# A change to a kernel

A Trainium2 kernel in raw Bass for eight cores. Each change is traced through the code before it is run; then its result is given, and at the end why.

## The inputs

From the reference program:

~~~python
kernel_name = 'mk_prb_d2_jaxref_r4_139f95'
~~~

The reference program's inputs, by name, type and shape, before any split over the cores:

~~~text
L0_attn_x: float32 [4, 1024, 256]
L0_attn_W_qkv: float32 [256, 768]
L0_attn_b_qkv: float32 [768]
L0_attn_W_out: float32 [256, 256]
L0_attn_b_out: float32 [256]
L0_ffn_Wq: float32 [256, 256]
L0_ffn_routers: float32 [255, 256]
L0_ffn_leaf_keys: float32 [256, 256]
L0_ffn_leaf_values: float32 [256, 256]
L0_ffn_Wout_w: float32 [256, 256]
L0_ffn_Wout_b: float32 [256]
L1_attn_W_kqv: float32 [256, 768]
L1_attn_b_kqv: float32 [768]
L1_attn_W_o: float32 [256, 256]
L1_attn_b_o: float32 [256]
L1_ffn_router_w: float32 [256, 8]
L1_ffn_gate_w: float32 [8, 256, 256]
L1_ffn_up_w: float32 [8, 256, 256]
L1_ffn_down_w: float32 [8, 256, 256]
L1_ffn_shared_gate_w: float32 [256, 512]
L1_ffn_shared_up_w: float32 [256, 512]
L1_ffn_shared_down_w: float32 [512, 256]
~~~

## The kernel

This version passes the check below. Parts that the changes do not touch are left out, as marked.

~~~python
from contextlib import ExitStack
import concourse.bass as bass
from concourse import mybir
F32 = mybir.dt.float32
BF16 = mybir.dt.bfloat16
F32R = mybir.dt.float32r
ACT = mybir.ActivationFunctionType
ALU = mybir.AluOpType
AX = mybir.AxisListType
P = 128
B, T, D = 4, 1024, 256
CORES = 8
PER_SEQ = CORES // B
TB = T // P
OWN = TB // PER_SEQ
C = OWN * P
KD = D // P
H, DK = 16, 16
NODE, DEPTH = 255, 8
E, ES = 8, 2
EA = E + ES
# ... lines 22 to 26 left out
G4 = 4
NG = H // G4
RUNS = [(3, 0, 0), (2, 0, 1), (1, 0, 2)]
PART_AT = ((0, 1, 2), (2, 1, 0))
ROWS = sum(n for n, _, _ in RUNS) * DK
MAXR = 3
TG = 8
GT = P // TG
Q4 = 4
UT = P // Q4
CH = 2
# ... lines 38 to 44 stand in the diff
ROWS_1 = ADDED + 3 * DK
PAIRS = G4 // 2
KQ_UNITS = [(0, 0), (2, 0), (0, 1), (1, 0), (3, 0), (1, 1)]
A_UNITS = [(p, s, i, part) for p in range(PAIRS) for i in range(OWN) for part in range((2 * (i + 1) * P + C - 1) // C) for s in range(2)]
NU = len(A_UNITS)
NQ = 2 * EA
# ... lines 51 to 60 left out
        self.eng, self.sem, self.n = eng, sem, 0
    def did(self, instruction):
        instruction.then_inc(self.sem, 1)
        self.n += 1
        self.eng.wait_ge(self.sem, self.n)
def spread(main, other):
    merged, k = [], 0
    for i, item in enumerate(main):
        merged += [item] * (item is not None)
        upto = len(other) * (i + 1) // len(main)
        merged += other[k:upto]
        k = upto
    return merged
# ... lines 74 to 78 left out
    order = []
    def of(kind, j, quads=False):
# ... lines 81 to 114 left out
    order = []
# ... lines 116 to 127 left out
def keys_order():
    order = [e for u in range(len(KQ_UNITS)) for e in [("KQ", 0, u)] + [("KS", 0, u - 1)] * (u > 0)]
    order += [("V", 0, 0), ("KS", 0, len(KQ_UNITS) - 1)]
    return order + [("V", 0, j) for j in range(1, TB)]
def find_max(g):
    order, of_pair = [], NU // PAIRS
    for u in range(NU):
        p, k = divmod(u, of_pair)
        order.append(("A", g, u))
        if k == 3 and p > 0:
            order.append(("NT", g, p - 1))
        if k == of_pair - 1:
            order.append(("N", g, p))
    return order + [("NT", g, PAIRS - 1)]
LEAD = 8
OUTPUT = [[("O1", 0, 0), ("O2", 0, 0)], [], [("O3", 0, 0)], [("O4", 0, n) for n in range(OWN)]]
LOAD = (45, 45, 36, 36, 25, 25, 15, 15)
def attention_order():
    steps = [(g, t) for g in range(NG) for t in range(TB)]
    maxima = [e for g in range(1, NG) for e in find_max(g)]
    per_group, at = len(maxima) // (NG - 1), LEAD
    order, end = [("S0", 0, 0), ("S1", 0, 0)] + [("YT", 0, j) for j in range(OWN)], []
    for k, (g, t) in enumerate(steps):
        upto = min(len(maxima), LEAD + per_group * g + per_group * sum(LOAD[:t + 1]) // sum(LOAD))
        found, at = maxima[at:upto], max(at, upto)
        cut = [len(found) * m // 4 for m in range(5)]
        main = [(e, *steps[k + 1]) for e in ("S0", "S1") if k + 1 < len(steps)] + [("PV", g, t)]
        to = order if g < NG - 1 else end
# ... lines 156 to 165 left out
def orders():
    first = range(CH)
    enter = lambda tiles: [(e, 0, j) for e in ("norm0", "turn0") for j in tiles]
    low = lambda tiles: [("low0", 0, j) for j in tiles]
# ... lines 170 to 178 left out
    rest = [e for i in range(OWN + 2, TB + 3) for event in slot(i)
            for e in [event] + [None] * (3 if i > TB and event[0] in ("ctx0", "clow0", "add0", "norm1", "turn1") else 0)]
    cut = rest.index(("low1", 0, OWN - 1)) + 7
    alone += rest[:cut] + [("logits", 0, 0)]
    beside = rest[cut:]
    experts, end = expert_order(), 5
    lead = find_max(1)[:LEAD]
    beside = spread(beside + keys_order() + find_max(0), experts[:-end]) + spread(lead, experts[-end:])
    return alone, beside, *attention_order()
ALONE, BESIDE, LAST, END = orders()
ORDER = ALONE + BESIDE + LAST + END
LAST_READ = {"turn0": "xlow_ready", "qk0": "qk_whole", "vg0": "tanh_done", "max0": "m0_maxed", "negT0": "nr0_ready",
# ... lines 191 to 197 left out
    bank, before, last = {}, {}, {}
    for part, ring in ((ALONE, BANKS_ALONE), (BESIDE, BANKS_BESIDE), (LAST, BANKS_LAST), (END, BANKS_END)):
        turn = 0
        for event in part:
# ... lines 202 to 209 left out
BANK, BANK_BEFORE = share_banks()
def build(nc, x, rows, w_qkv, b_qkv, w_out, b_out0, wq, routersT, leafT, woutT, wout_b, w_kqv, b_kqv, b_cols, w_o,
          b_o, router_w, w_gate, w_up, w_down, out):
    ctx = ExitStack()
    with ctx:
        def sb(name, shape, dt=F32):
            return ctx.enter_context(nc.sbuf_tensor(name, shape, dt))
        xs = sb("xs", [P, TB, D])
        w1_r = sb("w1_r", [P, 2, KD, 3 * D], F32R)
# ... lines 219 to 229 stand in the diff
        ident2 = sb("ident2", [P, 2, P], BF16)
        mask_q = sb("mask_q", [P, 2, P], BF16)
# ... lines 232 to 236 left out
        var = sb("var", [P, 2 * TB])
        rstd = sb("rstd", [P, 2 * TB])
# ... lines 239 to 245 stand in the diff
        ns = sb("ns", [P, G4, OWN, MAXR], BF16)
        rc = sb("rc", [P, NG, OWN, G4])
# ... lines 248 to 255 left out
        base = nc.sbuf_base
        arena = sb("arena", [P, AREA])
        free, pieces = [0], []
        def take(shape, dt=F32, rows=P):
            words = 1
            for n in shape:
                words *= n
            if dt == BF16:
                words //= 2
            pieces.append(nc.alloc_sbuf_tensor_at(f"piece{len(pieces)}", [rows, *shape], dt, offset=base + 4 * free[0]))
# ... lines 266 to 282 stand in the diff
        leaf = [take([D // 2, 2]) for _ in range(2)]
        xn = [take([D]) for _ in range(2)]
        experts_at = free[0]
# ... lines 286 to 293 stand in the diff
        ww = [take([2, KD, 3 * FF], F32R) for _ in range(WW)]
        raw = [take([KD, 3 * FF]) for _ in range(2)]
# ... lines 296 to 303 left out
        free[0] = staging_at
        wout_s, wo_s = (take([KD, D]) for _ in range(2))
        wq_s, rT_s, lT_s, wwT_s = (take([KD, D]) for _ in range(4))
        w0_s = take([KD, 3 * D])
        free[0] = end_at - KD * 3 * D
        w1_s = take([KD, 3 * D])
        free[0] = experts_at + (WW - 1) * 2 * KD * 3 * FF
        braw = take([5 * D], rows=1)
        blow = take([4 * D], F32R, rows=1)
        free[0] = hidden_at
        KS0.append(take([CH, Q4, H, UT], BF16))
# ... lines 315 to 322 stand in the diff
        cT = [take([2, C], F32R) for _ in range(KD)]
        YT = take([KD, C])
# ... lines 325 to 332 stand in the diff
        scr_own = nc.dram_tensor("scr_own", (2, TG, UT), BF16).ap()
# ... lines 334 to 336 left out
        rows_k0, rows_q0 = scr_own[0], scr_own[1]
# ... lines 338 to 349 stand in the diff
            "parts_stored0 parts_stored1 v_done v_evac lg_done lg_evac lshifted lprobs_ready cmb_ready cmbT_done cmbT_ready "
            "cmb_stored stack0 stack1 stack2 stack3 a_scored a_maxed ns_ready nsT_done nr_ready "
            "s_scored p_ready pv_done c_evac ctxT_done cn_done woT_done wohigh_ready wolow_ready "
            "wo_done wo_added "
            "cb0 cb1 gu_done th_ready gated hs_ready hf_ready hhigh_ready hlow_ready y_done "
            "y_evac yT_done y_added stored").split()}
        stack_0, stack = [s[f"stacked{j}"] for j in range(TB)], [s[f"stack{g}"] for g in range(NG)]
        raw_loaded, cb_loaded = [s["raw0"], s["raw1"]], [s["cb0"], s["cb1"]]
        v0_stored, v0_loaded = [s["v0_stored0"], s["v0_stored1"]], [s["v0_loaded0"], s["v0_loaded1"]]
        c0_stored, c0_loaded = [s["c0_stored0"], s["c0_stored1"]], [s["c0_loaded0"], s["c0_loaded1"]]
        def bank_reads(event):
            return [(s[LAST_READ[kind]], g * PER_GROUP.get(kind, 0) + n + 1) for kind, g, n in BANK_BEFORE.get(event, ())]
# ... lines 362 to 368 stand in the diff
            j, b = divmod(u, Q4)
# ... lines 370 to 372 left out
        def scores(stack_, p, s_, at, n):
            return stack_[HALF * s_:HALF * s_ + ROWS_1, p, at:at + n]
# ... lines 375 to 381 stand in the diff
        @block.sync
        def _(sp):
            xv = x.rearrange("(n p) d -> p n d", p=P)
            wv = lambda w: w.rearrange("(k p) n -> p k n", p=P)
            row = lambda a: a.rearrange("(o n) -> o n", o=1)
            def load_expert(e):
                if e >= 2:
                    sp.wait_ge(s["elow_done"], e - 1)
                for o, w in enumerate((w_gate, w_up, w_down)):
                    sp.dma_start(raw[e % 2][:, :, o * FF:(o + 1) * FF], wv(w[e])).then_inc(raw_loaded[e % 2], 16)
            def load_runs(dst, keys, part, sem):
                at = 0
# ... lines 394 to 414 stand in the diff
                    ch, side = divmod(n, 2)
# ... lines 416 to 421 stand in the diff
                    sp.wait_ge(s["partsq_stored"], 16 * (ch + 1))
                    sp.wait_ge(s["partsk_stored"], 16 * (ch + 1))
                    if ch == 1:
                        sp.wait_ge(s["low_done"], 2)
                    elif ch > 1:
                        sp.wait_ge(s["e0_scored"], Q4 * (LAST_IN_PLACE[n] + 1))
# ... lines 428 to 449 stand in the diff
                        sp.dma_start(dst, wv(src)).then_inc(s["w_loaded"], 16)
                elif kind == "wload":
                    load_expert(n)
                elif kind == "routeT":
                    sp.wait_ge(s["cmbT_ready"], 1)
                    sp.dma_start(scr_cmb, cT8).then_inc(s["cmb_stored"], 16)
                elif kind == "KS" and n % 3 == 2:
                    m = n // 3
# ... lines 458 to 463 stand in the diff
            sp.wait_ge(s["stored"], OWN * 16)
        @block.gpsimd
        def _(pool):
            G = nc.gpsimd
            step = Steps(pool, s["p_step"])
# ... lines 469 to 473 left out
            def power(at, n, count):
                pool.wait_ge(s["var_ready"], count)
                G.tensor_tensor(rstd[:, at:at + n], var[:, at:at + n], half[:, 0:n], ALU.pow).then_inc(s["rstd_ready"], 1)
# ... lines 477 to 488 stand in the diff
            for side in range(2):
                for tile, compare, fill, sign in ((mask_q, ALU.is_ge, NEG, 1), (mask_k, ALU.is_ge, NEG, -1), (ident2, ALU.not_equal, 1.0, 1)):
                    to = tile[HALF * side:HALF * (side + 1), :, :]
                    step.did(G.affine_select(out=to, in_=to, compare_op=compare, fill=fill, base=0,
# ... lines 493 to 503 stand in the diff
                pool.wait_ge(s["gate_ready"], j + 1)
                G.tensor_tensor(tree[0][:, 0:1], one[:, :], g[:, 0:1], ALU.subtract)
                step.did(G.tensor_tensor(tree[0][:, 1:2], one[:, :], g[:, 0:1], ALU.mult))
                for l in range(1, DEPTH):
# ... lines 508 to 515 left out
                    else:
# ... lines 517 to 525 stand in the diff
                    pool.wait_ge(s["ehigh_done"], n + 1)
                    G.tensor_tensor(ww[n % WW][:, 1, :, :], raw[n % 2], ww[n % WW][:, 0, :, :].bitcast(F32),
                                    ALU.subtract).then_inc(s["elow_done"], 1)
                elif kind == "M":
# ... lines 530 to 533 left out
                    else:
# ... lines 535 to 537 left out
                        G.tensor_tensor(h, h, cb[r % 2], ALU.mult).then_inc(s["hf_ready"], 1)
                elif kind == "X":
                    pool.wait_ge(s["hhigh_ready"], n + 1)
# ... lines 541 to 561 stand in the diff
        @block.vector
        def _(dve):
            V = nc.vector
            step = Steps(dve, s["d_step"])
            def low(to, whole, high):
                return V.tensor_tensor(to, whole, high.bitcast(F32), ALU.subtract)
            def variances(tile0, at, n):
                for j in range(n):
                    i = V.bn_stats(st[:, at + j, :], xs[:, tile0 + j, :])
                step.did(i)
                for j in range(n):
                    i = V.bn_aggr(mv[:, at + j, :], st[:, at + j, :])
                step.did(i)
# ... lines 575 to 584 stand in the diff
                step.did(V.tensor_scalar(to[0], nm_, -1.0, None, ALU.mult))
                step.did(V.scalar_tensor_tensor(rest, nm_, -1.0, to[0], ALU.mult, ALU.subtract))
                step.did(V.tensor_copy(to[1], rest))
                return V.tensor_tensor(to[2], rest, to[1], ALU.subtract)
# ... lines 589 to 605 left out
            for kind, g, n in ORDER:
                event = (kind, g, n)
                if kind == "stats0":
# ... lines 609 to 615 stand in the diff
                elif kind == "low0":
# ... lines 617 to 619 left out
                elif kind == "split0":
# ... lines 621 to 623 left out
                    whole = XF0[side].rearrange("p j c k t -> p (j c) (k t)")
                    step.did(V.tensor_tensor(whole, whole, to[0], ALU.subtract))
                    step.did(V.tensor_copy(to[1], whole))
                    V.tensor_tensor(to[2], whole, to[1], ALU.subtract).then_inc(s["split_ready"], 1)
# ... lines 628 to 645 stand in the diff
                    j, b = divmod(n, Q4)
                    dve.wait_ge(s["m0_scored"], n + 1)
                    V.tensor_reduce(nm0[:, :].rearrange("p (c b) -> p c b", b=Q4)[:, :, b], in_quads(PS[:, BANK[event], :]),
                                    AX.X, ALU.max).then_inc(s["m0_maxed"], 1)
                elif kind == "neg0":
# ... lines 651 to 662 stand in the diff
                        last = low(token_order(clT[n % 2][:, 1, k, :]), by_quarter(k), token_order(clT[n % 2][:, 0, k, :]))
# ... lines 664 to 668 left out
                elif kind == "add0":
                    dve.wait_ge(s["out_done"], n + 1)
                    V.tensor_tensor(xs[:, n, :], PS[:, BANK["out0", 0, n], 0:D], xs[:, n, :], ALU.add).then_inc(s["x2_done"], 1)
                elif kind == "stats1":
# ... lines 673 to 679 stand in the diff
                elif kind == "low1":
# ... lines 681 to 742 left out
        def _(act):
# ... lines 744 to 749 left out
            for kind, g, n in ORDER:
# ... lines 751 to 754 left out
                elif kind == "qk0":
                    ch, side = divmod(n, 2)
# ... lines 757 to 767 left out
                    act.wait_ge(s["qk_whole"], n + 1)
# ... lines 769 to 777 stand in the diff
                    A.copy(lw_r[:, 0, :, :], PS[:, 2:4, 0:D]).then_inc(s["high_done"], 1)
                elif kind == "weights0" and n == 3:
                    act.wait_ge(s["w_loaded"], 4 * 16)
# ... lines 781 to 783 left out
                elif kind == "vg0":
# ... lines 785 to 792 left out
                    A.activation(gates[:, 0:NODE], gates[:, 0:NODE], ACT.Copy, scale=0.5, bias=0.5).then_inc(s["gate_ready"], 1)
                elif kind == "negT0":
# ... lines 795 to 801 stand in the diff
                        act.wait_ge(s["c0_done"], j)
                    act.wait_ge(s["e0_scored"], n + 1)
                    A.activation(PT0[b], in_quads(PS[:, BANK[event], :]), ACT.Exp, scale=SCALE).then_inc(s["e0_ready"], 1)
# ... lines 805 to 815 stand in the diff
                        act.wait_ge(s["out_done"], n - 1)
# ... lines 817 to 859 left out
                        spread_weights(r + 2)
                elif kind == "YE":
                    act.wait_ge(s["y_done"], NQ)
                    A.copy(YT, PS[:, ACC:ACC + KD, :]).then_inc(s["y_evac"], 1)
                elif kind == "KQ":
                    blk, half_ = KQ_UNITS[n]
                    act.wait_ge(s["kq_done"], n + 1)
                    if n == 0:
                        act.wait_ge(s["x2_done"], TB)
# ... lines 869 to 901 left out
        def _(pe):
# ... lines 903 to 914 left out
            for kind, g, n in ORDER:
# ... lines 916 to 940 left out
                elif kind == "vg0":
# ... lines 942 to 948 left out
                    three(PS[:, BANK[event], D:2 * D], lambda a, k: tile[:, a, k, :], lambda z, k: rq_r[:, z, k, :],
# ... lines 950 to 956 stand in the diff
                    last.then_inc(s["m0_scored"], 1)
                elif kind == "negT0":
# ... lines 959 to 965 stand in the diff
                    if b == 0:
                        pe.wait_ge(s["nr0_ready"], j + 1)
                    if n == 0:
                        pe.wait_ge(s["pick_ready"], 1)
# ... lines 970 to 976 stand in the diff
                    pe.wait_ge(v0_loaded[n % 2], 16 * (n // 2 + 1))
# ... lines 978 to 1045 left out
                          lambda z, k: w1_r[:, z, k, 2 * D:3 * D], False).then_inc(s["v_done"], 1)
                elif kind == "A":
                    p, side, i, part = A_UNITS[n]
                    w = a_width(i, part)
                    if n == 0:
                        pe.wait_ge(stack[g], 16 * 12)
# ... lines 1052 to 1058 stand in the diff
                    last.then_inc(s["a_scored"], 1)
                elif kind == "NT":
                    pe.wait_ge(s["ns_ready"], g * PAIRS + n + 1)
# ... lines 1062 to 1066 left out
                elif kind in ("S0", "S1"):
                    p, q0 = int(kind[1]), n // 2 * P
                    if n == 0:
                        pe.wait_ge(s["nr_ready"], g * PAIRS + p + 1)
                        if g == 0 and p == 0:
                            pe.wait_ge(s["hs_ready"], NQ)
                            pe.wait_ge(s["y_evac"], 1)
                    if 2 * (g * TB + n) + p >= 2:
# ... lines 1075 to 1081 stand in the diff
                            last = masked_tile(PS[:, 2 * p + side, 0:P], side, mask_k, which)
                    last.then_inc(s["s_scored"], 1)
                elif kind == "PV":
                    q0 = n // 2 * P
# ... lines 1086 to 1159 left out
    whole = np.empty((B, OWN, PER_SEQ, P, D), np.float32)
# ... lines 1161 to 1164 left out
~~~

## The check

Each version is built for the chip and then run in the instruction-level simulator with its race detector on. The run must end, and the outputs must be finite and agree with the reference within bounds. A version can fail by a data race, a semaphore race, a deadlock, NaN or inf, wrong values, a read of memory that it has not written, or a refusal by the build. The simulator fills memory that was never written with NaN and refuses most reads of bytes that still belong to an earlier tile.

## Change 1, to the kernel above

~~~diff
--- before.py
+++ after.py
@@ -38,7 +38,7 @@
 NCH = TB // CH
 CT_ = CH * P
 ROWS_0 = ROWS + TG
-MX0, MX = 64, GT * MAXR
+MX = GT * MAXR
 HALF = P // 2
 ADDED = MAXR + OWN
 RUNS_Q, RUNS_K = ((0, 2), (2, 1)), ((0, 1), (1, 2))
@@ -219,11 +219,10 @@
         wo_r = sb("wo_r", [P, 2, KD, D], F32R)
         rw_r = sb("rw_r", [P, 2, KD, E], F32R)
         rw_s = sb("rw_s", [P, KD, E])
-        pick_at = nc.sbuf_base
-        pick = sb("pick", [P, GT, P], BF16)[MX0:MX0 + MX, :, :]
-        bias_r = nc.alloc_sbuf_tensor_at("bias_r", [2, 4 * D], F32R, offset=pick_at)
+        pick = sb("pick", [P, GT], BF16)
+        bias_r = sb("bias_r", [P, 4 * D], F32R)
         BV0, BOUT, BV, BO = 0, D, 2 * D, 3 * D
-        ones_r = sb("ones_r", [2, P], F32R)
+        ones_r = sb("ones_r", [P, P], F32R)
         bcols = sb("bcols", [P, 4 * KD])
         ident = sb("ident", [P, P])
         identb = sb("identb", [P, P], BF16)
@@ -239,7 +238,7 @@
         xb = sb("xb", [P, 2, 2, KD, C], F32R)
         nm0 = sb("nm0", [P, GT])
         nr0 = sb("nr0", [P, GT])
-        ns0 = sb("ns0", [P, GT, MAXR], BF16)
+        ns0 = sb("ns0", [P, P], BF16)
         nmp = sb("nmp", [P, G4, OWN, 2])
         nm = sb("nm", [P, G4, OWN])
         nmr = sb("nmr", [P, G4, OWN])
@@ -266,17 +265,23 @@
             free[0] += (words + 7) // 8 * 8
             assert free[0] <= AREA, free[0]
             return pieces[-1][(slice(None),) * (1 + len(shape))]
+        def twice(shape):
+            at, both = free[0], []
+            for dt in (F32, F32R):
+                free[0] = at
+                both.append([take(shape, dt) for _ in range(2)])
+            return both
         w0_r = take([2, KD, 3 * D], F32R)
         rq_r, wout_r, lw_r = (take([2, KD, D], F32R) for _ in range(3))
         KS0, QS0 = [take([CH, Q4, H, UT], BF16)], [take([CH, Q4, H, UT], BF16)]
         XF0 = [take([CH, Q4, KD, UT]) for _ in range(2)]
         parts0 = [take([CH, Q4, 3, KD, UT], BF16) for _ in range(2)]
         V0 = [take([GT, 32]) for _ in range(2)]
-        nrT = [take([P], BF16)[MX0:MX0 + MX, :] for _ in range(2)]
+        nrT = [take([P], BF16) for _ in range(2)]
         Vt = [take([H, DK]) for _ in range(2)]
         PT0 = [take([Q4, P]) for _ in range(Q4)]
         CA0 = take([H, P // Q4])
-        cS = take([Q4, 2, KD, P // Q4])
+        cS = take([Q4, KD + 1, P // Q4])
         clT = [take([2, 4, P], F32R) for _ in range(2)]
         gates = take([D])
         tree = [take([2 ** l]) for l in range(1, DEPTH)]
@@ -286,8 +291,8 @@
         free[0] = 0
         partsK = take([KD, 2, T], F32R)
         partsQ = take([KD, 2, C], F32R)
-        KS = [take([PAIRS, T], F32R) for _ in range(2)]
-        QS = [take([PAIRS, C], F32R) for _ in range(2)]
+        KS, KSr = twice([PAIRS, T])
+        QS, QSr = twice([PAIRS, C])
         vaug = take([TB, H, 32])
         assert free[0] <= experts_at
         free[0] = experts_at
@@ -315,8 +320,10 @@
         QS0.append(take([CH, Q4, H, UT], BF16))
         assert free[0] <= end_at - KD * 3 * D
         free[0] = experts_at
-        KS += [take([PAIRS, T], F32R) for _ in range(2)]
-        QS += [take([PAIRS, C], F32R) for _ in range(2)]
+        for whole, view, shape in ((KS, KSr, [PAIRS, T]), (QS, QSr, [PAIRS, C])):
+            more, more_r = twice(shape)
+            whole += more
+            view += more_r
         PT = [take([G4, C]) for _ in range(2)]
         ctxN = take([OWN, D])
         CA = take([C])
@@ -325,8 +332,8 @@
         assert free[0] <= end_at
         PS = ctx.enter_context(nc.psum_tensor("PS", [P, 8, C], F32))
         scr_qk0 = nc.dram_tensor("scr_qk0", (NCH, 2, CH, Q4, 3, DK, H // KD, KD, UT), BF16).ap()
-        scr_v0 = nc.dram_tensor("scr_v0", (TB, H, TG, GT, DK), F32).ap()
-        scr_c0 = nc.dram_tensor("scr_c0", (TB, Q4, 2 * KD, DK // KD, H, P // Q4), F32).ap()
+        scr_v0 = nc.dram_tensor("scr_v0", (2, H, TG, GT, 2 * DK), F32).ap()
+        scr_c0 = nc.dram_tensor("scr_c0", (TB, Q4, KD + 1, DK // KD, H, P // Q4), F32).ap()
         scr_k = nc.dram_tensor("scr_k", (KD, 2, DK, H // KD, T), F32).ap()
         scr_q = nc.dram_tensor("scr_q", (KD, 2, DK, H // KD, C), F32).ap()
         scr_cmb = nc.dram_tensor("scr_cmb", (E, C), F32).ap()
@@ -338,12 +345,13 @@
         rows_k1 = flat_rows[2 * K0:2 * K0 + K1].rearrange("(r t) -> r t", t=T)
         rows_q1 = flat_rows[2 * K0 + K1:2 * K0 + K1 + (MAXR + OWN) * C].rearrange("(r t) -> r t", t=C)
         s = {name: ctx.enter_context(nc.semaphore(name)) for name in (
-            "folds_loaded bcols_loaded x_loaded others_loaded w0_loaded w_loaded own_stored const_done pick_ready fold_done high_done low_done "
+            "folds_loaded bcols_loaded x0_loaded x1_loaded others_loaded w0_loaded wv_loaded w_loaded own_stored "
+            "own_loaded rows_copied1 rows_copied2 const_done zeros_ready pick_ready fold_done high_done low_done "
             "rest_done brow_loaded bsum_ready blow_ready bias_ready consts_ready ones_ready raw0 raw1 ehigh_done elow_done "
             "d_step p_step "
             "var_ready rstd_ready xn_ready xT_done xhigh_ready xlow_ready qk_done qk_whole qk_evac split_ready "
             "partsq_stored partsk_stored stacked0 stacked1 stacked2 stacked3 stacked4 stacked5 stacked6 stacked7 proj_done v0_ready tanh_done gate_ready "
-            "v0_stored0 v0_stored1 v0_loaded0 v0_loaded1 leaf_ready m0_scored m0_maxed n0_ready n0T_done nr0_ready "
+            "ones_stored0 ones_stored1 v0_stored0 v0_stored1 v0_loaded0 v0_loaded1 leaf_ready m0_scored m0_maxed n0_ready n0T_done nr0_ready "
             "e0_scored e0_ready c0_done c0_evac c0_stored0 c0_stored1 c0_loaded0 c0_loaded1 "
             "cx_ready cxhigh_ready cxlow_ready lT_done lhigh_ready llow_ready out_done x2_done "
             "aug_ready ln_ready lnT_done bhigh_ready blow_ready1 kq_done kq_evac parts_ready "
@@ -362,7 +370,7 @@
         def buffer0(j):
             return 1 if j // CH == 1 else 0
         LAST_IN_PLACE = {j: max((b for b in range(j) if (buffer0(b), b % CH) == (buffer0(j), j % CH)), default=None) for j in range(TB)}
-        STACK_DMAS = [2 * len(RUNS) + 2 * (LAST_IN_PLACE[j] is None) for j in range(TB)]
+        STACK_DMAS = 2 * len(RUNS)
         def tokens(j, n=P):
             return slice(j % OWN * P, j % OWN * P + n)
         def quad_columns(stack_, rows_, u, c):
@@ -375,7 +383,7 @@
         in_tiles = lambda a: a.rearrange("p (s t) -> p s t", t=P)
         in_blocks = lambda a: a.rearrange("p (k t) -> p k t", k=KD)
         token_order = lambda a: a.rearrange("p (t c b) -> p c t b", c=Q4, b=Q4)
-        by_quarter = lambda k: cS[:, :, 0, k, :].rearrange("p c (t b) -> p c t b", b=Q4)
+        by_quarter = lambda k: cS[:, :, k, :].rearrange("p c (t b) -> p c t b", b=Q4)
         output = lambda j, k: PS[:, OUT_BANK + j // 2, j % 2 * D:(j % 2 + 1) * D] if k == 0 else PS[:, j, 0:D]
         in_quads = lambda a: a.rearrange("p (c t) -> p c t", c=Q4)
         block = ctx.enter_context(nc.Block())
@@ -394,21 +402,25 @@
                 for n, q_part, k_part in RUNS:
                     sp.dma_start(dst[at * DK:(at + n) * DK, :, :], part(k_part if keys else q_part, n)).then_inc(sem, 16)
                     at += n
-            def load_rows(j):
-                for dst, src in ((QS0[buffer0(j)], rows_q0), (KS0[buffer0(j)], rows_k0)):
-                    to = dst[ROWS:ROWS_0, j % CH, :, :, :].rearrange("p c h t -> p (c h) t")
-                    sp.dma_start(to, src.unsqueeze(1).to_broadcast([TG, Q4 * H, UT])).then_inc(stack_0[j], 16)
-            sp.dma_start(xs[:, 0:OWN, :], xv[:, 0:OWN, :]).then_inc(s["x_loaded"], 16)
-            sp.dma_start(w0_s, wv(w_qkv)).then_inc(s["w0_loaded"], 16)
+            def copy_rows(j, sem):
+                for stack_ in (QS0, KS0):
+                    place, first = (stack_[b][ROWS:ROWS_0, k, :, :, :].rearrange("p c h t -> p (c h t)")
+                                    for b, k in ((buffer0(j), j % CH), (0, 0)))
+                    sp.dma_start(place, first).then_inc(sem, 16)
+            sp.dma_start(xs[:, 0:CH, :], xv[:, 0:CH, :]).then_inc(s["x0_loaded"], 16)
+            sp.dma_start(w0_s[:, :, 0:2 * D], wv(w_qkv)[:, :, 0:2 * D]).then_inc(s["w0_loaded"], 16)
             sp.dma_start(bcols[:, :], b_cols).then_inc(s["bcols_loaded"], 16)
+            sp.dma_start(w0_s[:, :, 2 * D:3 * D], wv(w_qkv)[:, :, 2 * D:3 * D]).then_inc(s["wv_loaded"], 16)
+            sp.dma_start(xs[:, CH:OWN, :], xv[:, CH:OWN, :]).then_inc(s["x1_loaded"], 16)
+            for dst, src in ((wq_s, wq), (rT_s, routersT), (lT_s, leafT), (wwT_s, woutT)):
+                sp.dma_start(dst, wv(src)).then_inc(s["folds_loaded"], 16)
             for o, src in ((BV0, row(b_qkv)[:, 2 * D:3 * D]), (BOUT, row(b_out0)), (4 * D, row(wout_b)),
                            (BV, row(b_kqv)[:, 2 * D:3 * D]), (BO, row(b_o))):
                 sp.dma_start(braw[:, o:o + D], src).then_inc(s["brow_loaded"], 16)
-            for dst, src in ((wq_s, wq), (rT_s, routersT), (lT_s, leafT), (wwT_s, woutT)):
-                sp.dma_start(dst, wv(src)).then_inc(s["folds_loaded"], 16)
             sp.wait_ge(s["own_stored"], 2 * 16)
-            for j in range(CH):
-                load_rows(j)
+            for stack_, src in ((QS0, rows_q0), (KS0, rows_k0)):
+                to = stack_[0][ROWS:ROWS_0, 0, :, :, :].rearrange("p c h t -> p (c h) t")
+                sp.dma_start(to, src.unsqueeze(1).to_broadcast([TG, Q4 * H, UT])).then_inc(s["own_loaded"], 16)
             sp.dma_start(xs[:, OWN:TB, :], xv[:, OWN:TB, :]).then_inc(s["others_loaded"], 16)
             for kind, g, n in ORDER:
                 if kind == "split0":
@@ -416,6 +428,11 @@
                     sp.wait_ge(s["split_ready"], n + 1)
                     sp.dma_start(scr_qk0[ch, side].rearrange("j c a d h b t -> (d h) (j c a) (b t)"),
                                  parts0[side].rearrange("p j c a b t -> p (j c a) (b t)")).then_inc(s[("partsq_stored", "partsk_stored")[side]], 16)
+                    if n == 1:
+                        sp.wait_ge(s["ones_ready"], 2)
+                        for m in range(2):
+                            sp.dma_start(scr_v0[m].rearrange("g t c d -> (g t) (c d)"),
+                                         V0[m].rearrange("p c d -> p (c d)")).then_inc(s[f"ones_stored{m}"], 16)
                 elif kind == "stack0":
                     ch, j = divmod(n, CH)
                     buf = buffer0(n)
@@ -428,22 +445,30 @@
                     for dst, side in ((KS0[buf], 1), (QS0[buf], 0)):
                         part = lambda p, k: scr_qk0[ch, side, j, :, p:p + k].rearrange("c a d h b t -> (a d) c (h b t)")
                         load_runs(dst[:, j, :, :, :].rearrange("p c h t -> p c (h t)"), side == 1, part, stack_0[n])
-                    if ch > 0 and LAST_IN_PLACE[n] is None:
-                        load_rows(n)
+                    if n == 0:
+                        sp.wait_ge(s["own_loaded"], 2 * 16)
+                        copy_rows(1, s["rows_copied1"])
+                    elif n == 1:
+                        sp.wait_ge(s["low_done"], 2)
+                        for to in range(CH, 2 * CH):
+                            copy_rows(to, s["rows_copied2"])
                 elif kind == "vg0":
                     sp.wait_ge(s["v0_ready"], n + 1)
-                    sp.dma_start(scr_v0[n].rearrange("g t c d -> (t c) g d"), Vt[n % 2]).then_inc(v0_stored[n % 2], 16)
+                    if n < 2:
+                        sp.wait_ge(s[f"ones_stored{n}"], 16)
+                    else:
+                        sp.wait_ge(v0_loaded[n % 2], 16 * (n // 2))
+                    sp.dma_start(scr_v0[n % 2, :, :, :, 0:DK].rearrange("g t c d -> (t c) g d"), Vt[n % 2]).then_inc(v0_stored[n % 2], 16)
                 elif kind == "vload0":
-                    sp.wait_ge(s["ones_ready"], 2)
                     sp.wait_ge(v0_stored[n % 2], 16 * (n // 2 + 1))
                     if n >= 2:
                         sp.wait_ge(s["c0_done"], n - 1)
-                    sp.dma_start(V0[n % 2][:, :, 0:DK], scr_v0[n].rearrange("g t c d -> (g t) c d")).then_inc(v0_loaded[n % 2], 16)
+                    sp.dma_start(V0[n % 2].rearrange("p c d -> p (c d)"), scr_v0[n % 2].rearrange("g t c d -> (g t) (c d)")).then_inc(v0_loaded[n % 2], 16)
                 elif kind == "cload0":
-                    sp.wait_ge(c0_stored[n % 2], 16 * (n // 2 + 1))
+                    sp.wait_ge(c0_stored[n % 2], Q4 * 16 * (n // 2 + 1))
                     if n >= 1:
                         sp.wait_ge(s["cxlow_ready"], n)
-                    sp.dma_start(cS.rearrange("p c s b t -> p (c s b) t"),
+                    sp.dma_start(cS.rearrange("p c q t -> p (c q) t"),
                                  scr_c0[n].rearrange("c q d h t -> (d h) (c q) t")).then_inc(c0_loaded[n % 2], 16)
                 elif kind == "wload0":
                     for dst, src in ((wout_s, w_out), (w1_s, w_kqv), (wo_s, w_o), (rw_s[:, :, :], router_w)):
@@ -458,6 +483,21 @@
                     sp.wait_ge(s["parts_ready"], n + 1)
                     for scr, parts in ((scr_k, partsK), (scr_q, partsQ)):
                         sp.dma_start(scr[m].rearrange("a d h t -> (d h) a t"), parts[:, m, :, :].bitcast(F32)).then_inc(s[f"parts_stored{m}"], 16)
+                elif kind == "KS" and n in (3, 4) or kind == "YE":
+                    for g_ in {3: (0,), 4: (1,), 0: (2, 3)}[n]:
+                        sp.wait_ge(s[f"parts_stored{g_ // 2}"], 2 * 16)
+                        if g_ >= 2:
+                            sp.wait_ge(s["y_done"], NQ)
+                        for side in range(2):
+                            h0 = g_ % 2 * G4 + side
+                            for dst, scr, runs in ((KS[g_], scr_k, RUNS_K), (QS[g_], scr_q, RUNS_Q)):
+                                for at, n_parts in runs:
+                                    to = HALF * side + ADDED + at * DK
+                                    sp.dma_start(dst[to:to + n_parts * DK, :, :],
+                                                 scr[g_ // 2, 0:n_parts, :, h0:h0 + G4 - 1:2, :].rearrange("a d p t -> (a d) p t")).then_inc(stack[g_], 16)
+                            for dst, src, w in ((KS[g_], rows_k1, T), (QS[g_], rows_q1, C)):
+                                sp.dma_start(dst[HALF * side:HALF * side + ADDED, :, :],
+                                             src.unsqueeze(1).to_broadcast([ADDED, PAIRS, w])).then_inc(stack[g_], 16)
                 elif kind == "O4" and n >= OWN:
                     sp.wait_ge(s["wo_added"], n + 1)
                     sp.dma_start(out.rearrange("(n p) d -> p n d", p=P)[:, n - OWN, :], xs[:, n - OWN, :]).then_inc(s["stored"], 16)
@@ -477,12 +517,14 @@
             step.did(G.memset(ident[:, :], 0.0))
             step.did(G.affine_select(out=ident[:, :], in_=ident[:, :], compare_op=ALU.not_equal, fill=1.0,
                                      base=0, pattern=[[-1, P]], channel_multiplier=1))
-            G.tensor_scalar(ones_r[:, :], ident[0:2, :], 0.0, 1.0, ALU.mult, ALU.add).then_inc(s["consts_ready"], 1)
-            power(0, OWN, 1)
+            G.tensor_scalar(ones_r[:, :], ident[:, :], 0.0, 1.0, ALU.mult, ALU.add).then_inc(s["consts_ready"], 1)
+            G.memset(bias_r[:, :].bitcast(F32), 0.0).then_inc(s["zeros_ready"], 1)
+            power(0, CH, 1)
             pool.wait_ge(s["blow_ready"], 1)
             G.dma_start(bias_r[1:2, :], blow.bitcast(F32)).then_inc(s["bias_ready"], 16)
             for i in range(2):
-                G.memset(V0[i][:, :, DK:32], 1.0).then_inc(s["ones_ready"], 1)
+                G.memset(V0[i], 1.0).then_inc(s["ones_ready"], 1)
+            power(CH, CH, 2)
             step.did(G.memset(mask_q[:, :, :], 0.0))
             step.did(G.memset(mask_k[:, :, :], 0.0))
             step.did(G.memset(ident2[:, :, :], 0.0))
@@ -493,11 +535,11 @@
                                              pattern=[[sign * HALF, 2], [-sign, P]], channel_multiplier=sign))
             G.tensor_scalar(identb[:, :], ident[:, :], 1.0, None, ALU.mult).then_inc(s["const_done"], 1)
             pool.wait_ge(s["const_done"], 1)
-            step.did(G.memset(pick, 1.0))
-            step.did(G.affine_select(out=pick, in_=pick, compare_op=ALU.is_ge, fill=0.0,
-                                     base=0, pattern=[[-MAXR, GT], [0, P]], channel_multiplier=1))
-            G.affine_select(out=pick, in_=pick, compare_op=ALU.is_ge, fill=0.0,
-                            base=MAXR - 1, pattern=[[MAXR, GT], [0, P]], channel_multiplier=-1).then_inc(s["pick_ready"], 1)
+            step.did(G.memset(pick[:, :], 1.0))
+            step.did(G.affine_select(out=pick[:, :], in_=pick[:, :], compare_op=ALU.is_ge, fill=0.0,
+                                     base=0, pattern=[[-MAXR, GT]], channel_multiplier=1))
+            G.affine_select(out=pick[:, :], in_=pick[:, :], compare_op=ALU.is_ge, fill=0.0,
+                            base=MAXR - 1, pattern=[[MAXR, GT]], channel_multiplier=-1).then_inc(s["pick_ready"], 1)
             pool.wait_ge(s["pick_ready"], 1)
             def grow_tree(j):
                 g = gates
@@ -517,9 +559,9 @@
                         i.then_inc(s["leaf_ready"], 1)
             for kind, g, n in ORDER:
                 if kind == "stats0":
-                    power(OWN, OWN, 2)
+                    power(OWN, OWN, 3)
                 elif kind == "stats1":
-                    power(TB + n, 1, 3 + n)
+                    power(TB + n, 1, 4 + n)
                 elif kind == "tree0":
                     grow_tree(n)
                 elif kind == "WL" and n < WW:
@@ -541,21 +583,6 @@
                     pool.wait_ge(s["hf_ready"], n + 1)
                     G.tensor_tensor(HR[n % NHR][:, 1, :], HS[n % NHS], HR[n % NHR][:, 0, :].bitcast(F32),
                                     ALU.subtract).then_inc(s["hlow_ready"], 1)
-                elif kind == "V" and n in (1, 3) or kind == "YE":
-                    for g_ in {1: (0,), 3: (1,), 0: (2, 3)}[n]:
-                        pool.wait_ge(s[f"parts_stored{g_ // 2}"], 2 * 16)
-                        if g_ >= 2:
-                            pool.wait_ge(s["y_done"], NQ)
-                        for side in range(2):
-                            h0 = g_ % 2 * G4 + side
-                            for dst, scr, runs in ((KS[g_], scr_k, RUNS_K), (QS[g_], scr_q, RUNS_Q)):
-                                for at, n_parts in runs:
-                                    to = HALF * side + ADDED + at * DK
-                                    G.dma_start(dst[to:to + n_parts * DK, :, :],
-                                                 scr[g_ // 2, 0:n_parts, :, h0:h0 + G4 - 1:2, :].rearrange("a d p t -> (a d) p t")).then_inc(stack[g_], 16)
-                            for dst, src, w in ((KS[g_], rows_k1, T), (QS[g_], rows_q1, C)):
-                                G.dma_start(dst[HALF * side:HALF * side + ADDED, :, :],
-                                             src.unsqueeze(1).to_broadcast([ADDED, PAIRS, w])).then_inc(stack[g_], 16)
                 elif kind == "KQ" and n == 0:
                     pool.wait_ge(s["x2_done"], TB)
                     G.memset(vaug[:, :, :, DK:32], 1.0).then_inc(s["aug_ready"], 1)
@@ -575,10 +602,9 @@
                 V.tensor_scalar(var[:, at:at + n], mv[:, at:at + n, 1], EPS, None, ALU.add).then_inc(s["var_ready"], 1)
             V.memset(nmp[:, :, :, :], LOWEST)
             V.memset(rep8[:, :, :], -1.0)
-            dve.wait_ge(s["x_loaded"], 16)
-            variances(0, 0, OWN)
-            dve.wait_ge(s["brow_loaded"], 5 * 16)
-            V.tensor_tensor(braw[:, BOUT:BOUT + D], braw[:, BOUT:BOUT + D], braw[:, 4 * D:5 * D], ALU.add).then_inc(s["bsum_ready"], 1)
+            V.memset(ns0[:, :], 0.0)
+            dve.wait_ge(s["x0_loaded"], 16)
+            variances(0, 0, CH)
             def normed(to, j, at):
                 return V.tensor_scalar(to, xs[:, j, :], mv[:, at:at + 1, 0], rstd[:, at:at + 1], ALU.subtract, ALU.mult)
             def negated_parts(nm_, rest, to):
@@ -609,7 +635,7 @@
                     dve.wait_ge(s["others_loaded"], 16)
                     variances(OWN, OWN, OWN)
                 elif kind == "norm0":
-                    dve.wait_ge(s["rstd_ready"], 1 + n // OWN)
+                    dve.wait_ge(s["rstd_ready"], 1 + min(n // CH, 2))
                     if n >= 2:
                         dve.wait_ge(s["xT_done"], n - 1)
                     normed(xn[n % 2], n, n).then_inc(s["xn_ready"], 1)
@@ -628,18 +654,23 @@
                 elif kind == "weights0" and n == 0:
                     dve.wait_ge(s["high_done"], 1)
                     low(w0_r[:, 1, :, 0:2 * D], w0_s[:, :, 0:2 * D], w0_r[:, 0, :, 0:2 * D]).then_inc(s["low_done"], 1)
+                    dve.wait_ge(s["x1_loaded"], 16)
+                    variances(CH, CH, CH)
                 elif kind == "weights0" and n == 1:
+                    dve.wait_ge(s["brow_loaded"], 5 * 16)
+                    V.tensor_tensor(braw[:, BOUT:BOUT + D], braw[:, BOUT:BOUT + D], braw[:, 4 * D:5 * D], ALU.add).then_inc(s["bsum_ready"], 1)
                     dve.wait_ge(s["high_done"], 2)
+                    low(w0_r[:, 1, :, 2 * D:3 * D], w0_s[:, :, 2 * D:3 * D], w0_r[:, 0, :, 2 * D:3 * D])
+                    dve.wait_ge(s["high_done"], 3)
                     low(blow, braw[:, 0:4 * D], bias_r[0:1, :]).then_inc(s["blow_ready"], 1)
-                    low(w0_r[:, 1, :, 2 * D:3 * D], w0_s[:, :, 2 * D:3 * D], w0_r[:, 0, :, 2 * D:3 * D])
                 elif kind == "weights0" and n == 2:
-                    dve.wait_ge(s["high_done"], 3)
+                    dve.wait_ge(s["high_done"], 4)
                     low(rq_r[:, 1, :, :], PS[:, 0:2, 0:D], rq_r[:, 0, :, :])
                     low(lw_r[:, 1, :, :], PS[:, 2:4, 0:D], lw_r[:, 0, :, :]).then_inc(s["low_done"], 1)
                 elif kind == "weights0":
                     for m, (r, w) in enumerate(((wout_r, wout_s), (w1_r[:, :, :, :], w1_s), (wo_r[:, :, :, :], wo_s),
                                                 (rw_r[:, :, :, :], rw_s[:, :, :]))):
-                        dve.wait_ge(s["high_done"], m + 4)
+                        dve.wait_ge(s["high_done"], m + 5)
                         last = low(r[:, 1, :, :], w, r[:, 0, :, :])
                     last.then_inc(s["rest_done"], 1)
                 elif kind == "max0":
@@ -651,12 +682,13 @@
                     dve.wait_ge(s["m0_maxed"], Q4 * (n + 1))
                     if n >= 1:
                         dve.wait_ge(s["n0T_done"], n)
-                    negated_parts(nm0[:, :], nr0[:, :], [ns0[:, :, p] for p in range(MAXR)]).then_inc(s["n0_ready"], 1)
+                    negated_parts(nm0[:, :], nr0[:, :], [ns0[:, 0:MX].rearrange("p (g r) -> p g r", r=MAXR)[:, :, p] for p in range(MAXR)]).then_inc(s["n0_ready"], 1)
                 elif kind == "ctx0":
                     c_ = cS
                     dve.wait_ge(c0_loaded[n % 2], 16 * (n // 2 + 1))
-                    step.did(V.reciprocal(c_[:, :, 1, :, :], c_[:, :, 1, :, :]))
-                    V.tensor_tensor(c_[:, :, 0, :, :], c_[:, :, 0, :, :], c_[:, :, 1, :, :], ALU.mult).then_inc(s["cx_ready"], 1)
+                    step.did(V.reciprocal(c_[:, :, KD, :], c_[:, :, KD, :]))
+                    V.tensor_tensor(c_[:, :, 0:KD, :], c_[:, :, 0:KD, :], c_[:, :, KD, :].unsqueeze(2).to_broadcast([P, Q4, KD, P // Q4]),
+                                    ALU.mult).then_inc(s["cx_ready"], 1)
                 elif kind == "clow0":
                     dve.wait_ge(s["cxhigh_ready"], n + 1)
                     for k in range(KD):
@@ -673,7 +705,7 @@
                     dve.wait_ge(s["x2_done"], n + 1)
                     variances(n, TB + n, 1)
                 elif kind == "norm1":
-                    dve.wait_ge(s["rstd_ready"], 3 + n)
+                    dve.wait_ge(s["rstd_ready"], 4 + n)
                     if n >= 2:
                         dve.wait_ge(s["lnT_done"], n - 1)
                     normed(xn2[n % 2], n, TB + n).then_inc(s["ln_ready"], 1)
@@ -769,9 +801,11 @@
                     A.copy(parts0[side][:, :, :, PART_AT[side][0], :, :].rearrange("p j c k t -> p (j c) (k t)"),
                            XF0[side].rearrange("p j c k t -> p (j c) (k t)")).then_inc(s["qk_evac"], 1)
                 elif kind == "weights0" and n == 1:
+                    act.wait_ge(s["wv_loaded"], 16)
+                    A.copy(w0_r[:, 0, :, 2 * D:3 * D], w0_s[:, :, 2 * D:3 * D]).then_inc(s["high_done"], 1)
                     act.wait_ge(s["bsum_ready"], 1)
-                    A.copy(bias_r[0:1, :], braw[:, 0:4 * D])
-                    A.copy(w0_r[:, 0, :, 2 * D:3 * D], w0_s[:, :, 2 * D:3 * D]).then_inc(s["high_done"], 1)
+                    act.wait_ge(s["zeros_ready"], 1)
+                    A.copy(bias_r[0:1, :], braw[:, 0:4 * D]).then_inc(s["high_done"], 1)
                 elif kind == "weights0" and n == 2:
                     act.wait_ge(s["fold_done"], 1)
                     A.copy(rq_r[:, 0, :, :], PS[:, 0:2, 0:D])
@@ -795,7 +829,7 @@
                     act.wait_ge(s["n0T_done"], n + 1)
                     if n >= 2:
                         act.wait_ge(s["e0_scored"], Q4 * (n - 1))
-                    A.copy(nrT[n % 2], PS[MX0:MX0 + MX, BANK[event], 0:P]).then_inc(s["nr0_ready"], 1)
+                    A.copy(nrT[n % 2], PS[:, BANK[event], 0:P]).then_inc(s["nr0_ready"], 1)
                 elif kind == "exp0":
                     j, b = divmod(n, Q4)
                     if j >= 1:
@@ -805,11 +839,13 @@
                 elif kind == "pv0":
                     act.wait_ge(s["c0_done"], n + 1)
                     if n >= 1:
-                        act.wait_ge(c0_stored[(n - 1) % 2], 16 * ((n - 1) // 2 + 1))
+                        act.wait_ge(c0_stored[(n - 1) % 2], Q4 * 16 * ((n - 1) // 2 + 1))
                     A.copy(CA0.rearrange("p h (t b) -> p b h t", b=Q4),
                            PS[:, BANK[event], :].rearrange("p (b h t) -> p b h t", b=Q4, h=H)).then_inc(s["c0_evac"], 1)
                     act.wait_ge(s["c0_evac"], n + 1)
-                    act.dma_start(scr_c0[n].rearrange("c q d h t -> (c q d) (h t)"), CA0.rearrange("p h t -> p (h t)")).then_inc(c0_stored[n % 2], 16)
+                    for c in range(Q4):
+                        act.dma_start(scr_c0[n, c].rearrange("q d h t -> (q d) (h t)"),
+                                      CA0[32 * c:32 * c + (KD + 1) * DK // KD, :, :].rearrange("p h t -> p (h t)")).then_inc(c0_stored[n % 2], 16)
                 elif kind == "ctx0":
                     act.wait_ge(s["cx_ready"], n + 1)
                     if n >= 2:
@@ -950,7 +986,14 @@
                           True).then_inc(s["proj_done"], 1)
                 elif kind == "max0":
                     if n % Q4 == 0:
-                        pe.wait_ge(stack_0[n // Q4], 16 * STACK_DMAS[n // Q4])
+                        pe.wait_ge(stack_0[n // Q4], 16 * STACK_DMAS)
+                        rows_of = n // Q4
+                        if rows_of == 0:
+                            pe.wait_ge(s["own_loaded"], 2 * 16)
+                        elif rows_of == 1:
+                            pe.wait_ge(s["rows_copied1"], 2 * 16)
+                        elif rows_of == CH:
+                            pe.wait_ge(s["rows_copied2"], 4 * 16)
                     for c in range(Q4):
                         last = M.matmul(PS[:, BANK[event], c * P:(c + 1) * P], quad_columns(QS0, ROWS_0, n, c),
                                         quad_columns(KS0, ROWS_0, n, c), start=True, stop=True)
@@ -959,7 +1002,7 @@
                     if n == 0:
                         pe.wait_ge(s["const_done"], 1)
                     pe.wait_ge(s["n0_ready"], n + 1)
-                    M.matmul(PS[MX0:MX0 + MX, BANK[event], 0:P], ns0[:, :, :].rearrange("p g r -> p (g r)"), identb[:, :],
+                    M.matmul(PS[:, BANK[event], 0:P], ns0[:, :], identb[:, :],
                              start=True, stop=True).then_inc(s["n0T_done"], 1)
                 elif kind == "exp0":
                     j, b = divmod(n, Q4)
@@ -970,7 +1013,7 @@
                     for c in range(Q4):
                         to = PS[:, BANK[event], c * P:(c + 1) * P]
                         M.matmul(to, quad_columns(KS0, ROWS_0, n, c), quad_columns(QS0, ROWS_0, n, c), start=True, stop=False)
-                        last = M.matmul(to, pick[:, Q4 * c + b, :], nrT[j % 2], start=False, stop=True)
+                        last = M.matmul(to, pick[:, Q4 * c + b:Q4 * c + b + 1].to_broadcast([P, P]), nrT[j % 2], start=False, stop=True)
                     last.then_inc(s["e0_scored"], 1)
                 elif kind == "pv0":
                     pe.wait_ge(s["e0_ready"], Q4 * (n + 1))
@@ -1052,7 +1095,7 @@
                         pe.wait_ge(s["const_done"], 1)
                     own = 2 * i * P - part * C
                     masked = 0 <= own < w
-                    last = M.matmul(PS[:, BANK[event], 0:w], scores(QS[g], p, side, i * P, P), scores(KS[g], p, side, part * C, w),
+                    last = M.matmul(PS[:, BANK[event], 0:w], scores(QSr[g], p, side, i * P, P), scores(KSr[g], p, side, part * C, w),
                                     start=True, stop=not masked)
                     for which in range(2 * masked):
                         last = masked_tile(PS[:, BANK[event], own:own + P], side, mask_q, which)
@@ -1075,7 +1118,7 @@
                         pe.wait_ge(s["p_ready"], 2 * (g * TB + n) + p - 1)
                     own = n % 2 == 0
                     for side in range(2):
-                        last = M.matmul(PS[:, 2 * p + side, 0:C - q0], scores(KS[g], p, side, n * P, P), scores(QS[g], p, side, q0, C - q0),
+                        last = M.matmul(PS[:, 2 * p + side, 0:C - q0], scores(KSr[g], p, side, n * P, P), scores(QSr[g], p, side, q0, C - q0),
                                         start=True, stop=not own)
                     for which in range(2 * own):
                         for side in range(2):
~~~

### Trace

1. The hunks in order.
- MX0 goes and MX = GT*MAXR = 48.
- `twice` takes KS/KSr and QS/QSr at the same addresses as F32 and F32R. `nrT` becomes full height, and `cS` becomes [Q4, KD+1, 32].
- `scr_v0` has two slots with 32 columns; `scr_c0` has KD+1 blocks.
- New semaphores: x0/x1, wv_loaded, own_loaded, rows_copied1/2, zeros_ready, ones_stored0/1. STACK_DMAS becomes 6.
- SP: split loads, `copy_rows`, the ones store, `vg0` slot reuse, and KS/QS loads moved from Pool.
- Pool: the bias memset, a full V0 memset, a second `power`, and a smaller pick.
- DVE and ACT: split variances, `high_done` shifted by one, four context stores per tile.
- PE: row waits, a full-height `n0T`, a broadcast `pick`, and KSr/QSr operands.

2. Pick and maxima. After the two selects, pick[p, g] is 1 only where 0 <= p-3g <= 2. For g=0 these are p=0..2; for g=15, p=45..47. At p=48 and g=15, 2+45-48 = -1, so rows 48 to 127 are 0. Could 0 meet NaN there? `V.memset(ns0[:, :], 0.0)` fills columns 48..127, and `negated_parts` writes only columns 3g+r below 48. The transpose gives 128 finite rows, and `A.copy(nrT[n % 2], PS[:, BANK[event], 0:P])` copies all of them. The broadcast stationary operand repeats one column 128 times, as the old pick held it. Its step 0 is within the column-step range that the Trainium skill gives for fast weight load in its TensorE page. This closes.

3. Bias. The contraction is 128 if the unseen matmul takes all rows: row 0 high, row 1 low, the others 0, against ones. Pool memsets and increments `zeros_ready`; ACT waits for it before `A.copy(bias_r[0:1, :], ...)` and makes `high_done` 3. DVE waits 3, writes `blow`, and increments `blow_ready`; only then does Pool issue the DMA to row 1. `bias_ready` therefore orders memset, row 0 and row 1. Is the memset through `.bitcast(F32)` legal in a tensor read as F32R? Zero has the same bits in both forms. No printed rule refuses it, and the Trainium skill does not say; it stays a residual build risk.

4. `high_done`. Event 1 now brings 2 (weights) and 3 (bias), event 2 brings 4, and the last four bring 5..8. DVE waits 2, 3, 4 and m+5 = 5..8. Is there a cycle inside event 1? DVE adds braw and increments `bsum_ready` before waiting 2. ACT needs only `wv_loaded` for 2, then `bsum_ready` and `zeros_ready` for 3. No cycle.

5. Variances. `power(0, CH, 1)` takes tiles 0-1, `power(CH, CH, 2)` tiles 2-3, stats0 count 3, stats1 count 4+n. norm0 waits 1+min(n//2, 2): 1,1,2,2,3..3; norm1 waits 4+n, so the last is 11. The counts agree. Pool reaches power 2 only after `blow_ready`, which DVE produces at weights0 1. If norm0 2 stood before weights0 1, DVE would wait on itself. The lines of `orders` that place these events are left out, so nothing printed shows that cycle.

6. Row copies. Rows 96..103 of slot 0 are loaded by two DMAs: 32 on `own_loaded`. At stack0 0 SP waits 32 and copies to tile 1 (two DMAs, 32). At stack0 1 it waits `low_done` 2 and copies to tiles 2 and 3 (four DMAs, 64). PE waits 32, 32 and 64 at tiles 0, 1 and 2; tile 3 follows the wait at 2. Tiles 4..7 reuse buffer 0, where later stacks write only rows 0..95. Each stack has 3+3 = 6 DMAs, matching STACK_DMAS. The second buffer's old staging data is guarded by the same `low_done` 2 that guarded `load_rows(2)`. SP now blocks one stack earlier, but weights0 2 needs `fold_done`, whose loads were issued before the event loop. The order between is unseen.

7. V0 through DRAM. V0 is 1.0 everywhere. At split0 1, SP waits `ones_ready` 2 and stores both buffers as 128 rows of 512. vg0 0 and 1 wait their `ones_stored`, then overwrite columns 0..15; (t c) merges because t steps 512 = 16*32. vload0 waits the store and, from n=2, `c0_done` n-1. vg0 2 waits `v0_loaded[0]` 16, and vg0 7 waits `v0_loaded[1]` 48, the loads of tiles 1, 3 and 5. WAR and RAW are both closed. For progress, vload0 n-2 must precede vg0 n on SP. Those lines too are left out, though a two-buffer pipeline would give that order.

8. Context. CA0 partitions 32c..32c+23 hold 16 values and 8 copies of the sum. The DRAM tile is 3 blocks of 8. The load gives 128 partitions of (d h), 12 blocks of 32 words, which is `cS`. The reciprocal of block KD is followed by `step.did`, and the broadcast multiplies both k blocks. Four DMAs give 64 per tile: ACT waits 64*((n-1)//2+1) before reusing CA0, SP 64*(n//2+1). Tile n+2 stores only after n is counted, so one parity never holds two tiles in flight.

9. KS/QS. SP cannot cast: the Trainium skill's DMA page ties casts to GpSimd. KS and `scr_k` are both F32, so `scr_k` needs no cast. Who writes KSr's bytes? The DMA into KS at the same offset: `free[0] = at` before each dtype. In `whole += more` the lists are extended in place, so g=2,3 have both names.

10. Counts and reuse: per group, two sides times (2+2 runs + 2 rows) = 12 DMAs, and PE waits 16*12. KS 2 stores part 0 before KS 3 and KS 4 wait for it; KS 5 stores part 1 before YE. `parts_stored0` implies the KQ work after `x2_done` TB, so phase-0 data is dead. At YE, `y_done` NQ covers the expert area. The NT writer of the maxima rows is unseen; values from BF16 parts are exact in either type.

11. Space. `pick` falls from 4096 to 32 bytes and `bias_r` adds 4096. `ns0` goes from 96 to 256, `cS` shrinks, and the views add nothing. It fits.

12. No printed line yields a failure. The riskiest new access is the reused V0 DRAM slot, closed by `sp.wait_ge(v0_loaded[n % 2], 16 * (n // 2))`. The remaining risks are a cycle through the unseen order (steps 5 to 7) and a build refusal of the bitcast memset or of the two views. The forecast is a pass.

Verdict before the run: it passes the check (chance of passing: 62 in 100).

### Result

The version read memory that it had not written, or went out of bounds.

~~~text
RuntimeError: Attempt to read data for sbuf tensor piece44_93 (id: 87) accessed memory that's potentially conflicting with
  - piece42_91 (line 264, 
~~~

## Trying a fix

The message, cut after `line 264,`, names two `take` tensors. Counting the calls from `w0_r` as piece0, `xn` ends at piece35 and `partsK`, `partsQ` are 36 and 37. `KS, KSr = twice(...)` gives 38 to 41 and `QS, QSr` gives 42 to 45, so piece42 is `QS[0]` and piece44 is `QSr[0]`, at one offset. The SP DMAs write the former; `scores(QSr[g], ...)` reads the latter, whose bytes still belong to the former. Step 9 took the equal offset as enough. The repair needs one tensor per stack for writer and reader. SP cannot cast, so an F32R tensor with an F32 view of the same tensor at the DMA keeps its loads and the dtype likely used by the unseen maxima writer. `KSr` and groups 2 and 3 have the same slip.

~~~diff
--- before.py
+++ after.py
@@ -266,10 +266,4 @@
             assert free[0] <= AREA, free[0]
             return pieces[-1][(slice(None),) * (1 + len(shape))]
-        def twice(shape):
-            at, both = free[0], []
-            for dt in (F32, F32R):
-                free[0] = at
-                both.append([take(shape, dt) for _ in range(2)])
-            return both
         w0_r = take([2, KD, 3 * D], F32R)
         rq_r, wout_r, lw_r = (take([2, KD, D], F32R) for _ in range(3))
@@ -292,6 +286,6 @@
         partsK = take([KD, 2, T], F32R)
         partsQ = take([KD, 2, C], F32R)
-        KS, KSr = twice([PAIRS, T])
-        QS, QSr = twice([PAIRS, C])
+        KS = [take([PAIRS, T], F32R) for _ in range(2)]
+        QS = [take([PAIRS, C], F32R) for _ in range(2)]
         vaug = take([TB, H, 32])
         assert free[0] <= experts_at
@@ -321,8 +315,6 @@
         assert free[0] <= end_at - KD * 3 * D
         free[0] = experts_at
-        for whole, view, shape in ((KS, KSr, [PAIRS, T]), (QS, QSr, [PAIRS, C])):
-            more, more_r = twice(shape)
-            whole += more
-            view += more_r
+        KS += [take([PAIRS, T], F32R) for _ in range(2)]
+        QS += [take([PAIRS, C], F32R) for _ in range(2)]
         PT = [take([G4, C]) for _ in range(2)]
         ctxN = take([OWN, D])
@@ -494,8 +486,8 @@
                                 for at, n_parts in runs:
                                     to = HALF * side + ADDED + at * DK
-                                    sp.dma_start(dst[to:to + n_parts * DK, :, :],
+                                    sp.dma_start(dst[to:to + n_parts * DK, :, :].bitcast(F32),
                                                  scr[g_ // 2, 0:n_parts, :, h0:h0 + G4 - 1:2, :].rearrange("a d p t -> (a d) p t")).then_inc(stack[g_], 16)
                             for dst, src, w in ((KS[g_], rows_k1, T), (QS[g_], rows_q1, C)):
-                                sp.dma_start(dst[HALF * side:HALF * side + ADDED, :, :],
+                                sp.dma_start(dst[HALF * side:HALF * side + ADDED, :, :].bitcast(F32),
                                              src.unsqueeze(1).to_broadcast([ADDED, PAIRS, w])).then_inc(stack[g_], 16)
                 elif kind == "O4" and n >= OWN:
@@ -1096,5 +1088,5 @@
                     own = 2 * i * P - part * C
                     masked = 0 <= own < w
-                    last = M.matmul(PS[:, BANK[event], 0:w], scores(QSr[g], p, side, i * P, P), scores(KSr[g], p, side, part * C, w),
+                    last = M.matmul(PS[:, BANK[event], 0:w], scores(QS[g], p, side, i * P, P), scores(KS[g], p, side, part * C, w),
                                     start=True, stop=not masked)
                     for which in range(2 * masked):
@@ -1119,5 +1111,5 @@
                     own = n % 2 == 0
                     for side in range(2):
-                        last = M.matmul(PS[:, 2 * p + side, 0:C - q0], scores(KSr[g], p, side, n * P, P), scores(QSr[g], p, side, q0, C - q0),
+                        last = M.matmul(PS[:, 2 * p + side, 0:C - q0], scores(KS[g], p, side, n * P, P), scores(QS[g], p, side, q0, C - q0),
                                         start=True, stop=not own)
                     for which in range(2 * own):
~~~

Every stack now has one tensor, so the score matmuls read the tensor that the DMAs wrote. Offsets, the space total, the 12 loads per group and all waits stay as they were. Two risks remain: the build may refuse an F32 write into bytes that an F32R matmul reads, though the `bias_r` memset already writes that way, and a race or wrong value in the later attention part may have been hidden. A pass is the likelier outcome. Chance of passing: 73 in 100.

The patched version was refused by the build.

~~~text
DOES NOT COMPILE: [INTERNAL_ERROR] [NCC_INLA001] Unhandled exception with message: === BIR verification failed ===
Reason: Instruction output is consumed by FP32r matmult I-4169 but is not rounded to FP32r
Instruction: I-366
Opcode: DMACopy
Instruction Source: (DMACopy: I-366)Source Kernel "kernel:"File "kernel.py",line 491
Output index: 0
Argument AP:
Access Pattern: [[2048,7],[1024,2],[1,1024]]
Offset: 0
Memory Location: {piece38_87}@SB<0,91616>(128x8192)#Internal DebugInfo: <piece38_87||[128, 2, 1024]>
[cut]
~~~

### A second try, on top of the first

The split tensors are joined, but the first patch fell short: the build now refuses the F32 view at the DMA, the risk that the forecast named. In the cut message piece38 is `KS[0]`; `[2048,7]`, `[1024,2]`, `[1,1024]` at offset 0 are its ADDED = 7 rows, `PAIRS` and `T`, from `rows_k1`. An F32 to F32R DMA casts, which the Trainium skill's DMA page ties to GpSimd, so the move to SP is the line at fault. The repair returns the `KS` and `QS` loads to Pool at events V 1, V 3 and YE, with F32R destinations. The F32 memset of `bias_r`, also read by likely F32R matmuls, has the same form; a `tensor_scalar` like that of `ones_r` replaces it.

~~~diff
--- before.py
+++ after.py
@@ -476,19 +476,4 @@
                     for scr, parts in ((scr_k, partsK), (scr_q, partsQ)):
                         sp.dma_start(scr[m].rearrange("a d h t -> (d h) a t"), parts[:, m, :, :].bitcast(F32)).then_inc(s[f"parts_stored{m}"], 16)
-                elif kind == "KS" and n in (3, 4) or kind == "YE":
-                    for g_ in {3: (0,), 4: (1,), 0: (2, 3)}[n]:
-                        sp.wait_ge(s[f"parts_stored{g_ // 2}"], 2 * 16)
-                        if g_ >= 2:
-                            sp.wait_ge(s["y_done"], NQ)
-                        for side in range(2):
-                            h0 = g_ % 2 * G4 + side
-                            for dst, scr, runs in ((KS[g_], scr_k, RUNS_K), (QS[g_], scr_q, RUNS_Q)):
-                                for at, n_parts in runs:
-                                    to = HALF * side + ADDED + at * DK
-                                    sp.dma_start(dst[to:to + n_parts * DK, :, :].bitcast(F32),
-                                                 scr[g_ // 2, 0:n_parts, :, h0:h0 + G4 - 1:2, :].rearrange("a d p t -> (a d) p t")).then_inc(stack[g_], 16)
-                            for dst, src, w in ((KS[g_], rows_k1, T), (QS[g_], rows_q1, C)):
-                                sp.dma_start(dst[HALF * side:HALF * side + ADDED, :, :].bitcast(F32),
-                                             src.unsqueeze(1).to_broadcast([ADDED, PAIRS, w])).then_inc(stack[g_], 16)
                 elif kind == "O4" and n >= OWN:
                     sp.wait_ge(s["wo_added"], n + 1)
@@ -511,5 +496,6 @@
                                      base=0, pattern=[[-1, P]], channel_multiplier=1))
             G.tensor_scalar(ones_r[:, :], ident[:, :], 0.0, 1.0, ALU.mult, ALU.add).then_inc(s["consts_ready"], 1)
-            G.memset(bias_r[:, :].bitcast(F32), 0.0).then_inc(s["zeros_ready"], 1)
+            G.tensor_scalar(bias_r[:, :].rearrange("p (n q) -> p n q", q=P), ident[:, :].unsqueeze(1).to_broadcast([P, 4 * D // P, P]),
+                            0.0, 0.0, ALU.mult, ALU.add).then_inc(s["zeros_ready"], 1)
             power(0, CH, 1)
             pool.wait_ge(s["blow_ready"], 1)
@@ -576,4 +562,19 @@
                     G.tensor_tensor(HR[n % NHR][:, 1, :], HS[n % NHS], HR[n % NHR][:, 0, :].bitcast(F32),
                                     ALU.subtract).then_inc(s["hlow_ready"], 1)
+                elif kind == "V" and n in (1, 3) or kind == "YE":
+                    for g_ in {1: (0,), 3: (1,), 0: (2, 3)}[n]:
+                        pool.wait_ge(s[f"parts_stored{g_ // 2}"], 2 * 16)
+                        if g_ >= 2:
+                            pool.wait_ge(s["y_done"], NQ)
+                        for side in range(2):
+                            h0 = g_ % 2 * G4 + side
+                            for dst, scr, runs in ((KS[g_], scr_k, RUNS_K), (QS[g_], scr_q, RUNS_Q)):
+                                for at, n_parts in runs:
+                                    to = HALF * side + ADDED + at * DK
+                                    G.dma_start(dst[to:to + n_parts * DK, :, :],
+                                                 scr[g_ // 2, 0:n_parts, :, h0:h0 + G4 - 1:2, :].rearrange("a d p t -> (a d) p t")).then_inc(stack[g_], 16)
+                            for dst, src, w in ((KS[g_], rows_k1, T), (QS[g_], rows_q1, C)):
+                                G.dma_start(dst[HALF * side:HALF * side + ADDED, :, :],
+                                             src.unsqueeze(1).to_broadcast([ADDED, PAIRS, w])).then_inc(stack[g_], 16)
                 elif kind == "KQ" and n == 0:
                     pool.wait_ge(s["x2_done"], TB)
~~~

The loads have the form, engine, events and 12 counts per group of the passing kernel, so every writer of `KS` and `QS` in print outputs F32R. The bias fill covers 8 * 128 = 1024 columns from the finite `ident` and keeps `zeros_ready`. The broadcast input on Pool is a small new risk. Later attention work may still hide a race or a wrong value from the other parts of the change; these weigh less than the parts carried over. Chance of passing: 84 in 100.

The patched version passed the check.

The patched version passed and was not run on a chip. The patch cures the ownership fault: each stack is written and read under one tensor, loaded by a casting DMA. It gives up the move of the `KS` and `QS` loads to SP. "The F32 memset of `bias_r`" as the same slip is unproven: the failing version carried it and reached the simulator. No run tested its replacement alone. The maxima writer's dtype was a guess.

## Why change 1 failed

Before the change, each entry of `KS` and `QS` was one tensor, F32R for the Pool loads and for the matmuls alike.

A DMA through `.bitcast(F32)` writes the right number of bytes in the right tensor, but its output is F32. The Pool load into an F32R destination is a casting DMA, which supplied the accepted output dtype and so let one tensor serve writer and reader. The separate F32 and F32R tensors let the changed kernel get as far as the simulator, where the first rule stopped it.

On a chip the two names are one address, and PE waits for `stack[g]`, 16 * 12, so the reported fault is likely the checker's objection only (not run).

The trace in hindsight. Step 9 went wrong. It asked "Who writes KSr's bytes?" and closed with "The DMA into KS at the same offset: `free[0] = at` before each dtype." A search for writes through `KSr` or `QSr` finds only PE reads in the printed code, and `twice` creates separate tensors through `alloc_sbuf_tensor_at`, so the refusal was visible beforehand.

The same step noted that SP cannot cast, then accepted the move because both sides were F32. It did not ask what the cast had supplied: an F32R output for the matmul. The patched version needs it back.

Step 12 did name the two views, but as a possible build refusal; the build went through and the simulated read failed. Its sentence "No printed line yields a failure" was false: the printed `twice` and the printed matmul operands yield this one. Its riskiest access, the reused V0 slot, was not the fault.

Recounted, the semaphore totals of steps 4 to 8 and 10 stand.

To carry over. When a change allocates a second tensor over the same bytes to alter the dtype, check that each read goes through the tensor, or a view of the tensor, through which the current bytes were written. An equal offset and a correct wait do not satisfy this simulator's ownership rule.
